# A change to a kernel

A Trainium2 kernel in raw Bass. Each change is traced through the code before it is run; then its result is given, and at the end why.

## The inputs

From the reference program:

~~~python
kernel_name = 'mk_adaln_d2_jaxref_r8_8c3f34'
~~~

The reference program's inputs, by name, type and shape:

~~~text
L0_attn_x: float32 [1, 2048, 128]
L0_attn_Wq: float32 [128, 128]
L0_attn_bq: float32 [128]
L0_attn_Wk: float32 [128, 128]
L0_attn_bk: float32 [128]
L0_attn_Wv: float32 [128, 128]
L0_attn_bv: float32 [128]
L0_ffn_cn_w1: float32 [128, 128]
L0_ffn_cn_b1: float32 [128]
L0_ffn_cn_w2: float32 [128, 64]
L0_ffn_cn_b2: float32 [64]
L0_ffn_cn_w3: float32 [64, 32]
L0_ffn_cn_b3: float32 [32]
L0_ffn_cn_w4: float32 [32, 1]
L0_ffn_cn_b4: float32 [1]
L0_ffn_gc_w1: float32 [128, 64]
L0_ffn_gc_b1: float32 [64]
L0_ffn_gc_w2: float32 [64, 32]
L0_ffn_gc_b2: float32 [32]
L0_ffn_gc_w3: float32 [32, 1]
L0_ffn_gc_b3: float32 [1]
L0_ffn_adaptive_range: float32 [1]
L0_c: float32 [1, 128]
L0_wmod: float32 [128, 768]
L1_attn_W_qkv: float32 [128, 384]
L1_attn_b_qkv: float32 [384]
L1_attn_W_proj: float32 [128, 128]
L1_attn_b_proj: float32 [128]
L1_ffn_w_router: float32 [8, 128]
L1_ffn_w_fc: float32 [8, 64, 128]
L1_ffn_w_proj: float32 [8, 128, 64]
L1_c: float32 [1, 128]
L1_wmod: float32 [128, 768]
~~~

## The kernel

This version passes the check below. Parts that the changes do not touch are left out, as marked.

~~~python
from contextlib import ExitStack
import concourse.bass as bass
from concourse import mybir
P = 128
C = 512
TPC = C // P
ALU = mybir.AluOpType
ACT = mybir.ActivationFunctionType
AX = mybir.AxisListType
F32 = mybir.dt.float32
BF16 = mybir.dt.bfloat16
LN_EPS = 1e-5
GATE_FLOOR = 0.25
MASKED = -1e30
CYCLES = 3
HEAD_DIM_L1 = 8
EXPERTS = 8
BAND_EDGES = (-2.1972245773362196, -1.0986122886681098, 1.7346010553881064, 2.9444389791664403)
BAND_STEPS = (2.0, 7.0, 2.5)
BAND_BASE = 6.0
BAND_UNIT = 0.1
def build(nc, x, Wq, bq, Wk, bk, Wv, bv, cn_w1, cn_b1, cn_w2, cn_b2, cn_w3, cn_b3, cn_w4, cn_b4,
          gc_w1, gc_b1, gc_w2, gc_b2, gc_w3, gc_b3, adaptive_range, c0, wmod0,
          W_qkv, b_qkv, W_proj, b_proj, w_router, w_fc, w_proj, c1, wmod1, out):
    _, S, D = x.shape
    T = S // P
    G = S // C
# ... lines 28 to 31 left out
    with ExitStack() as ctx:
        def sb(name, shape, dt=F32):
            return ctx.enter_context(nc.sbuf_tensor(name, shape, dt))
        def sem(name):
            return ctx.enter_context(nc.semaphore(name))
        xres = sb("xres", [P, T, D])
        ybuf = sb("ybuf", [P, 3, S])
        yT = ybuf[:, 0, :]
        yT_last = ybuf[:, 2, :]
# ... lines 41 to 44 left out
        ident = sb("ident", [P, P])
# ... lines 46 to 73 left out
        gb0_diag = sb("gb0_diag", [P, P])
# ... lines 75 to 101 left out
        cpl_a = sb("cpl_a", [P, 1])
        cpl_b = sb("cpl_b", [P, 1])
# ... lines 104 to 119 left out
        st = sb("st", [P, 4 * T, 6])
# ... lines 121 to 123 left out
        nrm = sb("nrm", [P, G, TPC, P])
# ... lines 125 to 135 left out
        mult = sb("mult", [P, S], BF16)
# ... lines 137 to 144 left out
        vT = qT
        q1T = qT
        a1 = scores[:, 0, :].rearrange("p (r u t) -> p r u t", r=2, u=2)
        th = scores[:, 1, :].rearrange("p (r u t) -> p r u t", r=2, u=2)
        cpl = band[:, 0:2, :].rearrange("p b t -> p (b t)").bitcast(F32).rearrange("p (r u t) -> p r u t", r=2, u=2)
        gain = band[:, 2:4, :].rearrange("p b t -> p (b t)").bitcast(F32).rearrange("p (r u t) -> p r u t", r=2, u=2)
# ... lines 151 to 165 left out
        sc4 = ctx.enter_context(nc.psum_tensor("sc4", [P, 4, C], F32))
        turn2 = ctx.enter_context(nc.psum_tensor("turn2", [P, 2, C], F32))
        b6 = ctx.enter_context(nc.psum_tensor("b6", [P, C], F32))
        b7 = ctx.enter_context(nc.psum_tensor("b7", [P, C], F32))
        bank = [sc4[:, i, :] for i in range(4)] + [turn2[:, i, :] for i in range(2)] + [b6[:, :], b7[:, :]]
# ... lines 171 to 195 left out
        dve_chain = sem("dve_chain")
# ... lines 197 to 199 left out
        stats_ready = sem("stats_ready")
        rstd_ready = sem("rstd_ready")
        norm_ready = sem("norm_ready")
# ... lines 203 to 218 left out
        h2_psum = [sem(f"h2_psum{r}") for r in range(2)]
        h2_ready = [sem(f"h2_ready{r}") for r in range(2)]
        h3_psum = [sem(f"h3_psum{r}") for r in range(2)]
        h3_ready = [sem(f"h3_ready{r}") for r in range(2)]
        z_psum = [sem(f"z_psum{r}") for r in range(2)]
        th_ready = [sem(f"th_ready{r}") for r in range(2)]
        y_ready = [sem(f"y_ready{r}") for r in range(2)]
        tw_psum = sem("tw_psum")
        tw_ready = sem("tw_ready")
        ctx_ready = sem("ctx_ready")
        gc_psum = sem("gc_psum")
        gc_ready = sem("gc_ready")
        gain_ready = sem("gain_ready")
        ffnT_psum = sem("ffnT_psum")
        q1_ready = sem("q1_ready")
        bn_done = sem("bn_done")
        s1_psum = sem("s1_psum")
        s1_ready = sem("s1_ready")
        signs_ready = sem("signs_ready")
        max1_ready = sem("max1_ready")
        bands_done = sem("bands_done")
        exp1_done = sem("exp1_done")
        p1T_psum = sem("p1T_psum")
        p1T_ready = sem("p1T_ready")
        attn1_psum = sem("attn1_psum")
# ... lines 244 to 256 left out
        def nchunks(i):
            return (i + TPC) // TPC
        def first_chunk(i):
            return sum(nchunks(j) for j in range(i))
        def width(i, c):
            return min(C, (i + 1) * P - c * C)
        SRING = 4
        REST = ((0, 3), (0, 4), (0, 5), (1, 0), (1, 1), (1, 3), (1, 4))
        KV_JOBS = (("k", 0, 2), ("v", 0, 3), ("q", 0, 0), ("k", 1, 1), ("v", 1, 2), ("k", 2, 3), ("k", 3, 4),
                   ("v", 2, 5), ("v", 3, 4), ("q", 1, 7), ("q", 2, 6), ("q", 3, 7))
        HALF = 2 * C
        HALVES = S // HALF
        TWIST_BANK = (6, 5, 7, 1)
        CONTEXT_BANK = 7
        FFN_OUT_BANK = (0, 1, 4, 5)
        LAST_LN_BANK = [bank[b] for b in (0, 2, 3, 7)]
        LOGIT_BANK = 1
        FC_BANK = (2, 3, 6)
        OUT_BANK = (4, 7)
        PICK_BANK = (0, 5)
        ONEHOT_PARTS = ((0, 8), (8, 12), (12, 16))
        def onehot_psum(h):
            a, b = ONEHOT_PARTS[h]
            at = (0, 2 * P, 2 * P)[h]
            return oh_ps[min(h, 1)][0:EXPERTS, at:at + (b - a) * P]
        QKV_JOBS = 4 * G
        def chunk_of(r, u):
            return 2 * (1 - r) + u
        def tiles_ahead(i):
            if i + 2 < 2 * TPC:
                return [i + 2]
            return [i + 1] if 2 * TPC <= i + 1 < T else []
        SIDE_STEPS = QKV_JOBS + G - 1 - 5
        def side_bank(j):
            return bank[4 + j] if j < 4 else bank[4]
        x_t = x.rearrange("a (t p) d -> p (a t) d", p=P)
        out_t = out.rearrange("a (t p) d -> p (a t) d", p=P)
        def col(w):
            return w.rearrange("(p a) -> p a", a=1)
# ... lines 296 to 334 left out
        FFN_LOADS = 19
        @block.gpsimd
        def _(pool):
# ... lines 338 to 354 left out
            def ln_rstd(ph, g):
                n = ph * G + g
                s = slice(n * TPC, (n + 1) * TPC)
                pool.wait_ge(stats_ready, n + 1)
                pool.tensor_scalar(veps[:, s], mv[:, s, 1], LN_EPS, None, ALU.add).then_inc(pool_chain, 1)
                pool.wait_ge(pool_chain, n + (3 if ph == 0 else 4))
                pool.tensor_tensor(rstd[:, s], veps[:, s], neghalf[:, :], ALU.pow).then_inc(rstd_ready, 1)
            for g in range(G):
# ... lines 363 to 378 left out
            for g in range(G):
                pool.wait_ge(norm_ready, g + 1)
                pool.tensor_tensor(xres[:, g * TPC:(g + 1) * TPC, :], xres[:, g * TPC:(g + 1) * TPC, :],
                                   add0_row[:, :].unsqueeze(1).to_broadcast([P, TPC, P]),
                                   ALU.add).then_inc(res_biased, 1)
            for g in range(G):
                ln_rstd(1, g)
            for g in range(G):
                ln_rstd(2, g)
            def place_query(j, u):
                pool.tensor_copy(qbuf[:, u, :], q1T[:, bass.ds(j * P, P)]).then_inc(q1_ready, 1)
            def next_query(j, u):
                pool.wait_ge(s1_psum, (j - 1) * HALVES)
                place_query(j, u)
            def last_rstd(g):
                s = slice(3 * T, 3 * T + TPC)
                pool.wait_ge(stats_ready, g + (3 * G + 1))
                pool.tensor_tensor(veps[:, s], mv[:, s, 1], epsilon[:, :], ALU.add).then_inc(pool_chain, 1)
                pool.wait_ge(pool_chain, g + (3 * G + 4))
                pool.tensor_tensor(rstd[:, s], veps[:, s], neghalf[:, :], ALU.pow).then_inc(rstd_ready, 1)
                pool.tensor_copy(xres[:, bass.ds(g * TPC, TPC), :], attended[:, :, :]).then_inc(res_biased, 1)
            pool.wait_ge(kv_ready, 3)
            place_query(0, 0)
            place_query(1, 1)
            pool.wait_ge(wvp_ready, 1)
            for g in range(G):
                pool.wait_ge(norm_ready, 2 * G + g + 1)
                pool.tensor_tensor(xres[:, g * TPC:(g + 1) * TPC, :], xres[:, g * TPC:(g + 1) * TPC, :],
                                   add1_row[:, :].unsqueeze(1).to_broadcast([P, TPC, P]),
                                   ALU.add).then_inc(res_biased, 1)
            def negate_max(j, u):
                pool.wait_ge(max1_ready, j + 1)
                pool.tensor_tensor(negmax1[:, u:u + 1], max1[:, u:u + 1], minus_unit[:, :], ALU.mult)\
                  .then_inc(bands_done, 1)
            next_query(2, 0)
            negate_max(0, 0)
            next_query(3, 1)
            negate_max(1, 1)
            pool.wait_ge(kv_ready, len(KV_JOBS))
# ... lines 418 to 433 left out
        def _(act):
# ... lines 435 to 441 left out
            act.wait_ge(ld_c, 32)
            nc.scalar.activation(tanh_c[:, :], c_col[:, :], ACT.Tanh, scale=0.5).then_inc(tanh_c_ready, 1)
            act.wait_ge(w0T_psum, 1)
            nc.scalar.activation(wqkvT0[:, 0:2, :], bank[0].rearrange("p (n e) -> p n e", n=4)[:, 0:2, :],
                                 ACT.Copy).then_inc(w0T_ready, 1)
            def affine(dst, g, src, layer, shift, scale):
                return nc.scalar.activation(dst[:, g * C:(g + 1) * C], src, ACT.Identity,
                                            bias=modc[:, layer, shift:shift + 1],
                                            scale=modp[:, layer, scale:scale + 1])
            def fetch_side(j):
# ... lines 452 to 463 left out
                else:
                    ins = nc.scalar.activation(kT[:, g * C:(g + 1) * C], src, ACT.Identity, bias=bqk0[:, 1:2])
                ins.then_inc(side_ready, 1)
            act.wait_ge(mod_ready, 1)
            for j in range(4):
                fetch_side(j)
            def exp_tile(i):
                act.wait_ge(negmax_ready, i + 1)
                if i >= 3:
                    act.wait_ge(attn_psum, i - 2)
                for c in range(nchunks(i)):
                    w = width(i, c)
                    nc.scalar.activation(probs0[i % 3][:, c * C:c * C + w],
                                         bank[(first_chunk(i) + c) % SRING][:, 0:w], ACT.Exp,
                                         bias=negmax[:, i:i + 1],
                                         accum_out=rs[:, i, c:c + 1]).then_inc(exp_done, 1)
# ... lines 480 to 492 left out
            def fetch_twisted(k):
                act.wait_ge(tw_psum, k + 1)
                nc.scalar.activation(vT[:, k * C:(k + 1) * C], bank[TWIST_BANK[k]], ACT.Copy).then_inc(tw_ready, 1)
            def gelu1(r, u, cyc):
                act.wait_ge(h1_psum[r], cyc * 2 + (u + 1))
                nc.scalar.activation(a1[:, r, u, :], bank[2 * r + u], ACT.Gelu, bias=cb1[:, :])\
                  .then_inc(h1_ready[r], 1)
            def gelu2(r, cyc):
                act.wait_ge(h2_psum[r], cyc + 1)
                nc.scalar.activation(a2[:, r, :], bank[4 + r], ACT.Gelu, bias=cb2[:, :]).then_inc(h2_ready[r], 1)
            def gelu3(r, cyc):
                act.wait_ge(h3_psum[r], cyc + 1)
                nc.scalar.activation(a3[:, r, :], bank[4 + r][0:2 * H3, :], ACT.Gelu, bias=cb3[:, :])\
                  .then_inc(h3_ready[r], 1)
            def tanh_z(r, cyc):
                for u in range(2):
                    act.wait_ge(z_psum[r], cyc * 2 + (u + 1))
                    nc.scalar.activation(th[:, r, u, :], bank[(6, 2)[r] + u], ACT.Tanh, bias=cb4h[:, :], scale=0.5)\
                  .then_inc(th_ready[r], 1)
            fetch_twisted(0)
            fetch_twisted(1)
# ... lines 514 to 530 left out
            def cycle_act(cyc):
                gelu3(1, cyc)
                gelu2(0, cyc)
                tanh_z(1, cyc)
                gelu3(0, cyc)
                tanh_z(0, cyc)
            with act.Fori(0, CYCLES - 1) as cyc:
                cycle_act(cyc)
                for r, u in ((1, 0), (1, 1), (0, 0)):
                    gelu1(r, u, cyc + 1)
                gelu2(1, cyc + 1)
                gelu1(0, 1, cyc + 1)
            cycle_act(CYCLES - 1)
            nc.scalar.activation(warm[:, :], ones[:, 0:1], ACT.Exp)
            def fetch_scores(j, u, h):
                act.wait_ge(s1_psum, j * HALVES + (h + 1))
                nc.scalar.activation(scores[:, u, h * HALF:(h + 1) * HALF], sc4[:, 2 * h:2 * h + 2, :]
                                     .rearrange("p b t -> p (b t)"), ACT.Copy).then_inc(s1_ready, 1)
            def sign_part(u, edge, a, b):
                return nc.scalar.activation(sign[:, u, edge, a:b], scores[:, u, a:b], ACT.Sign,
                                            bias=edge_bias[:, edge:edge + 1], scale=SCALE1)
            def first_norm_affine(g):
                act.wait_ge(lnT_psum, g + 1)
                affine(hT, g, bank[6 + g % 2], 1, 0, 1).then_inc(lnT_ready, 1)
            def fetch_kv(n):
                what, g, b = KV_JOBS[n]
                act.wait_ge(kv_psum, n + 1)
                if what == "v":
                    ins = nc.scalar.activation(v[:, g * TPC:(g + 1) * TPC, :],
                                               bank[b].rearrange("p (t e) -> p t e", t=TPC), ACT.Copy)
                else:
                    ins = nc.scalar.activation((q1T if what == "q" else kT)[:, g * C:(g + 1) * C], bank[b],
                                               ACT.Identity, bias=bqkv1[:, "qk".index(what):"qk".index(what) + 1])
                ins.then_inc(kv_ready, 1)
            first_norm_affine(0)
            for n in range(3):
                fetch_kv(n)
            first_norm_affine(1)
            fetch_kv(3)
            fetch_kv(4)
            first_norm_affine(2)
            first_norm_affine(3)
            fetch_scores(0, 0, 0)
            fetch_kv(5)
            fetch_kv(6)
            fetch_scores(0, 0, 1)
            for n in range(7, 11):
                fetch_kv(n)
            def exponentiate(j, u):
                act.wait_ge(bands_done, j + 1)
                nc.scalar.activation(probs[:, u, :], probs[:, u, :], ACT.Exp, bias=negmax1[:, u:u + 1],
                                     scale=BAND_UNIT * SCALE1, accum_out=rsum1[:, u:u + 1]).then_inc(exp1_done, 1)
            def attend_act(j, u, scores_too=True, meanwhile=((), ()), exp=True):
                if exp:
                    exponentiate(j, u)
# ... lines 586 to 598 left out
                if scores_too:
                    ins.then_inc(signs_ready, 1)
            for h in range(HALVES):
                fetch_scores(1, 1, h)
# ... lines 603 to 612 left out
            def last_affine(g):
                act.wait_ge(lnT_psum, G + g + 1)
                affine(hT, g, LAST_LN_BANK[g], 1, 3, 4).then_inc(lnT_ready, 1)
            def relu(n):
                act.wait_ge(fc_psum, n + 1)
                nc.scalar.activation(relu_h[n % 3], bank[FC_BANK[n % 3]], ACT.Relu).then_inc(relu_ready, 1)
            def fetch_onehot(h):
                a, b = ONEHOT_PARTS[h]
                act.wait_ge(ohT_psum, h + 1)
                nc.scalar.activation(ohT[:, a * P:b * P], onehot_psum(h), ACT.Copy).then_inc(ohT_ready, 1)
            attend_act(T - 4, 0)
            attend_act(T - 3, 1)
# ... lines 625 to 630 left out
            def square(n):
                act.wait_ge(picked_ready, n + 1)
                if n >= 2 * TPC:
                    act.wait_ge(moe_psum, n - 2 * TPC + 1)
                nc.scalar.activation(act2[:, n // TPC % 2, n % TPC, :], picked[n % 3], ACT.Square, scale=0.5)\
                  .then_inc(act_ready, 1)
# ... lines 637 to 647 left out
        def _(dve):
            links = [0]
            def link(ins):
                links[0] += 1
                ins.then_inc(dve_chain, 1)
                dve.wait_ge(dve_chain, links[0])
            def nrm_free(n):
                if n < G:
                    dve.wait_ge(side_psum, 4 * n + 1)
                elif n < 2 * G:
                    dve.wait_ge(side_psum, QKV_JOBS + n - G + 1)
                else:
                    dve.wait_ge(lnT_psum, n - 2 * G + 1)
            def ln_stats(n, g):
                for t in range(TPC):
                    last = nc.vector.bn_stats(st[:, n * TPC + t, :], xres[:, g * TPC + t, :])
                link(last)
                for t in range(TPC):
                    last = nc.vector.bn_aggr(mv[:, n * TPC + t, :], st[:, n * TPC + t, :])
                last.then_inc(stats_ready, 1)
            def ln_norm(n, g):
                dve.wait_ge(rstd_ready, n + 1)
                if n >= G:
                    nrm_free(n - G)
                for t in range(TPC):
                    k = n * TPC + t
                    last = nc.vector.tensor_scalar(nrm[:, n % G, t, :], xres[:, g * TPC + t, :],
                                                   mv[:, k, 0:1], rstd[:, k:k + 1], ALU.subtract, ALU.mult)
                last.then_inc(norm_ready, 1)
            dve.wait_ge(ld_x[0], 16)
            ln_stats(0, 0)
            ln_norm(0, 0)
            dve.wait_ge(tanh_c_ready, 1)
            dve.wait_ge(ident_ready, 1)
            link(nc.vector.scalar_tensor_tensor(out=silu_col[:, :], in0=tanh_c[:, :], scalar=1.0,
                                                in1=c_col[:, :], op0=ALU.add, op1=ALU.mult))
            for n in range(2):
                last = nc.vector.tensor_scalar(silu_b[:, n, :], ones[:, :], silu_col[:, n:n + 1], 0.5,
                                               ALU.mult, ALU.mult)
            last.then_inc(silu_ready, 1)
            def gate(out, sgn, mag, src, done=None):
                link(nc.vector.tensor_scalar(sgn, src, 0.0, 2.0, ALU.is_ge, ALU.mult))
                link(nc.vector.scalar_tensor_tensor(out=mag, in0=sgn, scalar=-1.0, in1=src,
                                                    op0=ALU.add, op1=ALU.mult))
                link(nc.vector.tensor_scalar(mag, mag, GATE_FLOOR, None, ALU.max))
                last = nc.vector.scalar_tensor_tensor(out=out, in0=sgn, scalar=-1.0, in1=mag,
                                                      op0=ALU.add, op1=ALU.mult)
                if done is None:
                    link(last)
                else:
                    last.then_inc(done, 1)
# ... lines 699 to 701 left out
            nc.vector.tensor_copy(modc[:, 0, 0:2], bank[1][:, 0:2])
            nc.vector.tensor_scalar(modp[:, 0, 0:2], bank[1][:, 0:2], 1.0, None, ALU.add).then_inc(mod_ready, 1)
            dve.wait_ge(w0T_ready, 1)
            link(nc.vector.tensor_copy(wvT0_raw[:, :], bank[0][:, 2 * P:3 * P]))
# ... lines 706 to 715 left out
            def other_modulation():
                dve.wait_ge(mod_fetched, 1)
                for dst, one in ((modc, 0.0), (modp, 1.0)):
                    nc.vector.tensor_scalar(dst[:, 0, 3:6], mod_raw[:, 0, 0:3], one, None, ALU.add)
                    nc.vector.tensor_scalar(dst[:, 1, 0:2], mod_raw[:, 0, 3:5], one, None, ALU.add)
                    nc.vector.tensor_scalar(dst[:, 1, 3:5], mod_raw[:, 0, 5:7], one, None, ALU.add)
                gate(gb0_col[:, :], gcol_sign[:, :], gcol_mag[:, :], mod_raw[:, 0, 2:3])
                nc.vector.tensor_scalar(gb0_diag[:, :], ident[:, :], gb0_col[:, :], None, ALU.mult)
                gate(gate_row[:, 1:3, :], gate_sign[:, 1:3, :], gate_mag[:, 1:3, :],
                     mod_raw[:, 1:3, :], mod_ready)
            def net_weights():
                dve.wait_ge(ld_ffn0, 16 * FFN_LOADS)
                nc.vector.tensor_scalar(w4b[:, :], ones[0:2 * H3, :], w4s[:, :], None, ALU.mult)
                nc.vector.tensor_scalar(g3b[:, :], ones[0:H3, :], g3s[:, :], None, ALU.mult)
                nc.vector.tensor_scalar(cb4h[:, :], cb4[:, :], 0.5, None, ALU.mult)
                nc.vector.tensor_scalar(gb3h[:, :], gb3s[:, :], 0.5, None, ALU.mult)
                nc.vector.tensor_scalar(cpl_b[:, :], arange[:, :], 0.3, None, ALU.mult)
                dve.wait_ge(ld_l1, 96)
                nc.vector.tensor_scalar(bv1_b[:, :], ones[:, :], bqkv1[:, 2:3], None, ALU.mult)\
                  .then_inc(ffn_w_ready, 1)
            def later_weights():
                nc.vector.tensor_copy(wfcT[:, :, :], bank[0].rearrange("p (c e) -> p c e", c=TPC))
                nc.vector.tensor_tensor(wpr[:, :, :], bank[1].rearrange("p (c e) -> p c e", c=TPC),
                                        gate_row[:, 2, :].unsqueeze(1).to_broadcast([P, TPC, P]), ALU.mult)\
                  .then_inc(wmoe_ready, 1)
            def row_max(i):
                n = nchunks(i)
                for c in range(n):
                    q = first_chunk(i) + c
                    dve.wait_ge(score_psum, q + 1)
                    last = nc.vector.tensor_reduce((negmax[:, i:i + 1] if n == 1 else mx[:, i, c:c + 1]),
                                                   bank[q % SRING][:, 0:width(i, c)], AX.X, ALU.max, negate=(n == 1))
                if n > 1:
                    link(last)
                    last = nc.vector.tensor_reduce(negmax[:, i:i + 1], mx[:, i, 0:n], AX.X, ALU.max, negate=True)
                last.then_inc(negmax_ready, 1)
            def fetch_pT(i, c):
                q = first_chunk(i) + c
                n = width(i, c) // P
                dve.wait_ge(pT_psum, q + 1)
                nc.vector.tensor_copy(pT[:, q % 2, 0:n, :],
                                      bank[5 + q % 2][:, 0:n * P].rearrange("p (t q) -> p t q", t=n))\
                  .then_inc(pT_ready, 1)
            def context_part(k):
                dve.wait_ge(side_ready, QKV_JOBS + k + 1)
                nc.vector.reduce_sum(ctx_parts[:, k:k + 1], yT[:, k * C:(k + 1) * C], AX.X)\
                  .then_inc(y_ready[1 - k // 2], 1)
            row_max(0)
            row_max(1)
            for i in range(T):
# ... lines 766 to 793 left out
                nc.vector.scalar_tensor_tensor(out=xres[:, i, :], in0=bank[7][:, 0:P], scalar=rinv[:, i:i + 1],
                                               in1=xres[:, i, :], op0=ALU.mult, op1=ALU.add).then_inc(attn_added, 1)
                if i % TPC == TPC - 1:
                    dve.wait_ge(attn_added, i + 1)
# ... lines 798 to 803 left out
            link(nc.vector.reduce_sum(ctx_sum[:, :], ctx_parts[:, :], AX.X))
            nc.vector.tensor_scalar(ctx_mean[:, :], ctx_sum[:, :], 1.0 / S, None, ALU.mult).then_inc(ctx_ready, 1)
            dve.wait_ge(wvp_psum, 1)
            nc.vector.tensor_tensor(wvp1[:, :], bank[4][:, 0:P], gate_row[:, 1, :], ALU.mult)
# ... lines 808 to 815 left out
            dve.wait_ge(tw_ready, G)
            def coupling(r, u, cyc):
                dve.wait_ge(th_ready[r], cyc * 2 + (u + 1))
                nc.vector.tensor_scalar(cpl[:, r, u, :], th[:, r, u, :], cpl_b[:, :], cpl_a[:, :],
                                        ALU.mult, ALU.add).then_inc(dve_chain, 1)
            def state(i, k):
                return ybuf[:, bass.ds(i, 1), k * C:(k + 1) * C].rearrange("p a t -> p (a t)")
            def couple(r, cyc, at):
                for u in range(2):
                    k = chunk_of(r, u)
                    coupling(r, u, cyc)
                    dve.wait_ge(dve_chain, at + (2 * u + 1))
                    nc.vector.tensor_tensor(gain[:, r, u, :], cpl[:, r, u, :], vT[:, k * C:(k + 1) * C], ALU.mult)\
                      .then_inc(dve_chain, 1)
                    dve.wait_ge(dve_chain, at + (2 * u + 2))
                    nc.vector.tensor_tensor(state(cyc + 1, k), state(cyc, k), gain[:, r, u, :], ALU.add)\
                      .then_inc(y_ready[r], 1)
            def lose(r, cyc, at):
                for u in range(2):
                    ins = nc.vector.tensor_tensor(loss[:, r, u, :], cpl[:, r, u, :], state(cyc, chunk_of(r, u)),
                                                  ALU.mult)
                ins.then_inc(dve_chain, 1)
                dve.wait_ge(dve_chain, at)
                for u in range(2):
                    k = chunk_of(r, u)
                    vs = vT[:, k * C:(k + 1) * C]
                    ins = nc.vector.tensor_tensor(vs, vs, loss[:, r, u, :], ALU.subtract)
                ins.then_inc(dve_chain, 1)
            with dve.Fori(0, CYCLES - 1) as cyc:
                couple(1, cyc, cyc * 12 + base)
                couple(0, cyc, cyc * 12 + (base + 4))
                lose(1, cyc, cyc * 12 + (base + 9))
                lose(0, cyc, cyc * 12 + (base + 11))
            links[0] = base + 12 * (CYCLES - 1)
            def last_gain(g):
                r, u = 1 - g // 2, g % 2
                coupling(r, u, CYCLES - 1)
                links[0] += 1
                dve.wait_ge(dve_chain, links[0])
                ins = nc.vector.tensor_tensor(gain[:, r, u, :], cpl[:, r, u, :], vT[:, g * C:(g + 1) * C], ALU.mult)
                if g < 2:
                    link(ins)
                    ys = yT_last[:, g * C:(g + 1) * C]
                    ins = nc.vector.tensor_tensor(ys, ys, gain[:, r, u, :], ALU.add)
                ins.then_inc(gain_ready, 1)
            def add_ffn(g):
                dve.wait_ge(ffnT_psum, g + 1)
                xs = xres[:, g * TPC:(g + 1) * TPC, :]
                link(nc.vector.tensor_tensor(xs, xs, bank[FFN_OUT_BANK[g]].rearrange("p (t e) -> p t e", t=TPC),
                                             ALU.add))
                ln_stats(2 * G + g, g)
            last_gain(0)
            last_gain(1)
            add_ffn(0)
            for g in range(1, G):
                if g + 1 < G:
                    last_gain(g + 1)
                add_ffn(g)
                ln_norm(2 * G + g - 1, g - 1)
            ln_norm(3 * G - 1, G - 1)
            BLINKS = 4
            def lower_bands(u, a, b):
                for k in range(2):
                    last = nc.vector.tensor_scalar(band[:, k, a:b], scores[:, u, a:b], BAND_EDGES[k] / SCALE1,
                                                   BAND_STEPS[k], ALU.is_ge, ALU.mult)
                return last
            def upper_steps(u, a, b):
                for k in range(2):
                    nc.vector.tensor_scalar(sign[:, u, k, a:b], scores[:, u, a:b], BAND_EDGES[2 + k] / SCALE1,
                                            2 * BAND_STEPS[2], ALU.is_ge, ALU.mult)
            def bands(j, slot, at, i=None, t=None, g=None):
                u = slot % 2
                s = scores[:, u, :]
                first = type(j) is int and j == 0
                if first:
                    for h in range(HALVES):
                        dve.wait_ge(s1_ready, h + 1)
                        upper_steps(u, h * HALF, (h + 1) * HALF)
                        last = lower_bands(u, h * HALF, (h + 1) * HALF)
                    last.then_inc(dve_chain, 1)
                else:
                    dve.wait_ge(s1_ready, j * HALVES + HALVES)
                    lower_bands(u, 0, S).then_inc(dve_chain, 1)
                if t == 0:
                    dve.wait_ge(res_biased, g + 2 * G)
                    dve.wait_ge(norm_ready, g + 3 * G)
                if i is not None:
                    add_attention(i, t)
                dve.wait_ge(dve_chain, at + 1)
                nc.vector.tensor_tensor(band_sum[:, 0, :], band[:, 0, :], band[:, 1, :], ALU.add)
                if i is not None:
                    dve.wait_ge(attn1_added, i + 1)
                    nc.vector.bn_stats(st[:, 3 * T + t, :], attended[:, t, :]).then_inc(bn_done, 1)
                if not first:
                    dve.wait_ge(signs_ready, j)
                nc.vector.tensor_tensor(band[:, 2, :], sign[:, u, 0, :], sign[:, u, 1, :], ALU.add)\
                  .then_inc(dve_chain, 1)
                dve.wait_ge(dve_chain, at + 2)
                if i is not None:
                    dve.wait_ge(bn_done, i + 1)
                step, start = (1.0, BAND_BASE - 2 * BAND_STEPS[2]) if first else (BAND_STEPS[2], BAND_BASE)
                nc.vector.tensor_scalar(band_sum[:, 1, :], band[:, 2, :], step, start,
                                        ALU.mult, ALU.add).then_inc(dve_chain, 1)
                if i is not None:
                    last = nc.vector.bn_aggr(mv[:, 3 * T + t, :], st[:, 3 * T + t, :])
                    if t == TPC - 1:
                        last.then_inc(stats_ready, 1)
                dve.wait_ge(dve_chain, at + 3)
                nc.vector.tensor_tensor(mult[:, :], band_sum[:, 0, :], band_sum[:, 1, :], ALU.add)\
                  .then_inc(dve_chain, 1)
                dve.wait_ge(dve_chain, at + 4)
                if not first:
                    dve.wait_ge(exp1_done, j)
# ... lines 929 to 933 left out
            def add_attention(i, t):
                dve.wait_ge(attn1_psum, i + 1)
                nc.vector.scalar_tensor_tensor(out=attended[:, t, :], in0=bank[6 + t % 2][:, 0:P],
                                               scalar=rinv1[:, t:t + 1],
                                               in1=xres[:, bass.ds(i, 1), :].rearrange("p a d -> p (a d)"),
                                               op0=ALU.mult, op1=ALU.add).then_inc(attn1_added, 1)
            def last_norm(g):
                dve.wait_ge(rstd_ready, g + (3 * G + 1))
                for t in range(TPC):
                    k = 3 * T + t
                    last = nc.vector.tensor_scalar(nrm[:, bass.ds(g, 1), t, :].rearrange("p a d -> p (a d)"),
                                                   attended[:, t, :], mv[:, k, 0:1], rstd[:, k:k + 1],
                                                   ALU.subtract, ALU.mult)
                last.then_inc(norm_ready, 1)
# ... lines 948 to 960 left out
            def lrelu_double(n):
                dve.wait_ge(relu_ready, n + 1)
                link(nc.vector.tensor_tensor(lrelu2[n % 2], bank[FC_BANK[n % 3]], relu_h[n % 3], ALU.add))
# ... lines 964 to 976 left out
            def pick_rows(n):
                dve.wait_ge(mask_psum, n + 1)
                if n >= 3:
                    dve.wait_ge(act_ready, n - 2)
                nc.vector.tensor_tensor(picked[n % 3], lrelu2[n % 2], bank[PICK_BANK[n % 2]], ALU.mult)\
                  .then_inc(picked_ready, 1)
# ... lines 983 to 990 left out
            def last_stats():
                add_attention(T - 1, TPC - 1)
                dve.wait_ge(attn1_added, T)
                for t in range(1, TPC):
                    last = nc.vector.bn_stats(st[:, 3 * T + t, :], attended[:, t, :])
                last.then_inc(bn_done, 1)
                dve.wait_ge(bn_done, T - 2)
                for t in range(1, TPC):
                    last = nc.vector.bn_aggr(mv[:, 3 * T + t, :], st[:, 3 * T + t, :])
                last.then_inc(stats_ready, 1)
            def add_experts(g):
                dve.wait_ge(moe_psum, (g + 1) * TPC)
                dve.wait_ge(res_biased, 3 * G)
                xs = xres[:, g * TPC:(g + 1) * TPC, :]
                nc.vector.tensor_tensor(xs, xs, bank[OUT_BANK[g % 2]].rearrange("p (t e) -> p t e", t=TPC), ALU.add)\
                  .then_inc(out_ready, 1)
# ... lines 1007 to 1023 left out
        def _(pe):
            mm = nc.tensor.matmul
            tr = nc.tensor.transpose
            def mod_column(dst, n, j):
                return mm(dst, wmod[:, n, j * P:(j + 1) * P], silu_b[:, n, 0:1], start=True, stop=True)
            def mod_row(dst, n, j):
                return mm(dst, silu_b[:, n, :], wmod[:, n, j * P:(j + 1) * P], start=True, stop=True)
# ... lines 1031 to 1040 left out
            def ln_transpose(n, dst):
                pe.wait_ge(norm_ready, n + 1)
                for t in range(TPC):
                    last = tr(dst[:, t * P:(t + 1) * P], nrm[:, n % G, t, :], ident[:, :])
                return last
# ... lines 1046 to 1067 left out
            def mod_rest():
                pe.wait_ge(ld_wmod[1], 16)
                pe.wait_ge(ld_wmod[2], 16)
                for k, (n, j) in enumerate(REST):
                    mod_column(bank[7][:, k:k + 1], n, j)
                mod_row(bank[7][:, P:2 * P], 1, 2)
                mod_row(bank[7][:, 2 * P:3 * P], 1, 5).then_inc(mod_psum, 1)
            def score_chunks(i):
                for c in range(nchunks(i)):
                    q = first_chunk(i) + c
                    w = width(i, c)
                    if q >= SRING:
                        pe.wait_ge(exp_done, q - SRING + 1)
                    diagonal = c == nchunks(i) - 1
                    last = mm(bank[q % SRING][:, 0:w], qT[:, i * P:(i + 1) * P], kT[:, c * C:c * C + w],
                              start=True, stop=not diagonal)
                    if diagonal:
                        last = mm(bank[q % SRING][:, w - P:w], identb[:, :], causal[:, :], start=False, stop=True)
                    last.then_inc(score_psum, 1)
            def transpose_probs(i, c):
                q = first_chunk(i) + c
                pe.wait_ge(exp_done, q + 1)
                if q >= 2:
                    pe.wait_ge(pT_ready, q - 1)
                for b in range(width(i, c) // P):
                    last = tr(bank[5 + q % 2][:, b * P:(b + 1) * P],
                              probs0[i % 3][:, c * C + b * P:c * C + (b + 1) * P], ident[:, :])
                last.then_inc(pT_psum, 1)
            def weigh_values(i, c):
                q = first_chunk(i) + c
                pe.wait_ge(pT_ready, q + 1)
                if c == 0 and i == 0:
                    pe.wait_ge(mod_fetched, 1)
                if c == 0 and i >= 1:
                    pe.wait_ge(attn_added, i)
                for b in range(width(i, c) // P):
                    k = c * TPC + b
                    last = mm(bank[7][:, 0:P], pT[:, q % 2, b, :], v[:, k, :], start=(k == 0), stop=(k == i))
                if c == nchunks(i) - 1:
                    last.then_inc(attn_psum, 1)
            def later_weights():
                pe.wait_ge(ld_l1, 96)
                pe.wait_ge(ld_moe, 96)
                for c in range(TPC):
                    tr(bank[0][:, c * P:(c + 1) * P], wfc_raw[:, c, :], ident[:, :])
                    tr(bank[1][:, c * P:(c + 1) * P],
                       wpr_raw[:, 2 * c:2 * c + 2, :].rearrange("p u h -> p (u h)"), ident[:, :])
                tr(bank[2][:, 0:P], wqkv1[:, 2, :], ident[:, :])
                tr(bank[2][:, P:P + EXPERTS], wr_raw[:, :], ident[0:EXPERTS, 0:EXPERTS]).then_inc(w1T_psum, 1)
# ... lines 1117 to 1138 left out
            def layer1(r, u, cyc):
                k = chunk_of(r, u)
                pe.wait_ge(y_ready[r], cyc * 2 + (u + 1))
                mm(bank[2 * r + u], w1s[:, :],
                   ybuf[:, bass.ds(cyc, 1), k * C:(k + 1) * C].rearrange("p a t -> p (a t)"),
                   start=True, stop=True).then_inc(h1_psum[r], 1)
            def twisted(k):
                mm(bank[TWIST_BANK[k]], twist[:, :], yT[:, k * C:(k + 1) * C], start=True, stop=True)\
                  .then_inc(tw_psum, 1)
# ... lines 1148 to 1159 left out
            def layer2(r, cyc):
                for u in range(2):
                    pe.wait_ge(h1_ready[r], cyc * 2 + (u + 1))
                    last = mm(bank[4 + r][u * H2:(u + 1) * H2, :], w2s[:, :], a1[:, r, u, :], start=True, stop=True)
                last.then_inc(h2_psum[r], 1)
            def layer3(r, cyc):
                pe.wait_ge(h2_ready[r], cyc + 1)
                mm(bank[4 + r][0:2 * H3, :], w3s[:, :], a2[:, r, :], start=True, stop=True).then_inc(h3_psum[r], 1)
            def layer4(r, cyc):
                pe.wait_ge(h3_ready[r], cyc + 1)
                for u in range(2):
                    mm(bank[(6, 2)[r] + u], w4b[u * H3:(u + 1) * H3, :], a3[u * H3:(u + 1) * H3, r, :],
                       start=True, stop=True).then_inc(z_psum[r], 1)
            def context_layer(k):
                pe.wait_ge(*((ctx_ready, 1) if k == 0 else (gc_ready, k)))
                w, a, m = ((g1s, ctx_mean, H2), (g2s, g_a1, H3), (g3b, g_a2, P))[k]
                mm(bank[CONTEXT_BANK][0:m, 0:1], w[:, :], a[:, :], start=True, stop=True).then_inc(gc_psum, 1)
            pe.wait_ge(tw_ready, G - 1)
            layer2(1, 0)
# ... lines 1179 to 1182 left out
            mm(bank[4][:, 0:P], wvT1[:, :], wproj1[:, :], start=True, stop=True)
            mm(bank[4][:, P:2 * P], bv1_b[:, :], wproj1[:, :], start=True, stop=True).then_inc(wvp_psum, 1)
            context_layer(2)
            pe.wait_ge(wvp_ready, 1)
            with pe.Fori(0, CYCLES - 1) as cyc:
                layer3(1, cyc)
                layer2(0, cyc)
                layer4(1, cyc)
                layer3(0, cyc)
                layer4(0, cyc)
                for r, u in ((1, 0), (1, 1), (0, 0)):
                    layer1(r, u, cyc + 1)
                layer2(1, cyc + 1)
                layer1(0, 1, cyc + 1)
            def output(g):
                r, u = 1 - g // 2, g % 2
                pe.wait_ge(gain_ready, g + 1)
                for t in range(TPC):
                    dst = bank[FFN_OUT_BANK[g]][:, t * P:(t + 1) * P]
                    last = mm(dst, yT_last[:, g * C + t * P:g * C + (t + 1) * P], gb0_diag[:, :], start=True, stop=(g < 2))
                    if g >= 2:
                        last = mm(dst, gain[:, r, u, t * P:(t + 1) * P], gb0_diag[:, :], start=False, stop=True)
                last.then_inc(ffnT_psum, 1)
            layer3(1, CYCLES - 1)
            layer2(0, CYCLES - 1)
            layer4(1, CYCLES - 1)
            layer3(0, CYCLES - 1)
            layer4(0, CYCLES - 1)
            output(0)
            output(1)
            output(2)
            def features(dst, g, n):
                return mm(dst, wqkv1[:, n, :], hT[:, g * C:(g + 1) * C], start=True, stop=True)
            def kv_job(n):
                what, g, b = KV_JOBS[n]
                before = [m for m in range(n) if KV_JOBS[m][2] == b]
                if before:
                    pe.wait_ge(kv_ready, before[-1] + 1)
                pe.wait_ge(lnT_ready, g + 1)
                if what == "v":
                    for t in range(TPC):
                        last = mm(bank[b][:, t * P:(t + 1) * P], hT[:, g * C + t * P:g * C + (t + 1) * P],
                                  wvp1[:, :], start=True, stop=True)
                else:
                    last = features(bank[b], g, "qk".index(what))
                last.then_inc(kv_psum, 1)
            def first_norm(g):
                if g >= 2:
                    pe.wait_ge(lnT_ready, g - 1)
                ln_transpose(2 * G + g, bank[6 + g % 2]).then_inc(lnT_psum, 1)
            def early_scores(h, n):
                pe.wait_ge(kv_ready, n)
                for c in range(2 * h, 2 * h + 2):
                    last = mm(bank[c], qbuf[:, 0, :], kT[:, c * C:(c + 1) * C], start=True, stop=True)
                last.then_inc(s1_psum, 1)
            pe.wait_ge(th_ready[0], 2 * CYCLES)
            pe.wait_ge(th_ready[1], 2 * CYCLES)
            first_norm(0)
            output(3)
            for n in range(3):
                kv_job(n)
            first_norm(1)
            kv_job(3)
            kv_job(4)
            first_norm(2)
            first_norm(3)
            pe.wait_ge(q1_ready, 1)
            early_scores(0, 4)
            kv_job(5)
            kv_job(6)
            early_scores(1, 7)
            kv_job(7)
            kv_job(8)
            def score_tile(j, u):
                pe.wait_ge(q1_ready, j + 1)
                for h in range(HALVES):
                    pe.wait_ge(s1_ready, (j - 1) * HALVES + (h + 1))
                    for c in range(2 * h, 2 * h + 2):
                        last = mm(bank[c], qbuf[:, u, :], kT[:, c * C:(c + 1) * C], start=True, stop=True)
                    last.then_inc(s1_psum, 1)
            def turn(j, u, h, first=False):
                if h == 0:
                    pe.wait_ge(exp1_done, j + 1)
                if not (first and h == 0):
                    pe.wait_ge(p1T_ready, j * HALVES + h)
                for k in range(HALF // P):
                    last = tr(turn2[:, k // TPC, k % TPC * P:(k % TPC + 1) * P],
                              probs[:, u, h * HALF + k * P:h * HALF + (k + 1) * P], ident[:, :])
                last.then_inc(p1T_psum, 1)
            def weigh(j, u, h, early=False):
                if h == 0 and not early:
                    pe.wait_ge(attn1_added, j - 1)
                pe.wait_ge(p1T_ready, j * HALVES + (h + 1))
                for k in range(h * HALF // P, (h + 1) * HALF // P):
                    last = mm(bank[6 + u][:, 0:P], pT[:, k // TPC, k % TPC, :], v[:, k, :],
                              start=(k == 0), stop=(k == T - 1))
                if h == 1:
                    last.then_inc(attn1_psum, 1)
            def attend(j, u, start=False, early=False, meanwhile=None):
                turn(j, u, 0, first=start)
                if not start:
                    weigh(j - 1, 1 - u, 1)
                if meanwhile:
                    meanwhile()
                turn(j, u, 1)
                weigh(j, u, 0, early)
# ... lines 1289 to 1300 left out
            def logits(g):
                pe.wait_ge(lnT_ready, G + g + 1)
                for t in range(TPC):
                    k = g * TPC + t
                    last = mm(bank[LOGIT_BANK][:, k * EXPERTS:(k + 1) * EXPERTS], hT[:, k * P:(k + 1) * P], wrT[:, :],
                              start=True, stop=True)
                return last
            def expand(n):
                g, c = n // TPC, n % TPC
                if n >= 3:
                    pe.wait_ge(picked_ready, n - 2)
                mm(bank[FC_BANK[n % 3]], wfcT[:, c, :], hT[:, g * C:(g + 1) * C], start=True, stop=True).then_inc(fc_psum, 1)
            def pick(n):
                g, c = n // TPC, n % TPC
                if n >= 2:
                    pe.wait_ge(picked_ready, n - 1)
                mm(bank[PICK_BANK[n % 2]], expert_sel[:, c, :, :].rearrange("p u h -> p (u h)"),
                   ohT[:, g * C:(g + 1) * C], start=True, stop=True).then_inc(mask_psum, 1)
            def contract(n):
                g, c = n // TPC, n % TPC
                pe.wait_ge(act_ready, n + 1)
                if c == 0 and g >= 2:
                    pe.wait_ge(out_ready, g - 1)
                for t in range(TPC):
                    last = mm(bank[OUT_BANK[g % 2]][:, t * P:(t + 1) * P], act2[:, g % 2, c, t * P:(t + 1) * P],
                              wpr[:, c, :], start=(c == 0 and t == 0),
                              stop=(c == TPC - 1 and t == TPC - 1))
                last.then_inc(moe_psum, 1)
            def turn_onehot(h):
                a, b = ONEHOT_PARTS[h]
                pe.wait_ge(onehot_ready, 1 if h < 2 else 2)
                for t in range(a, b):
                    last = tr(onehot_psum(h)[:, (t - a) * P:(t - a + 1) * P], onehot[:, t, :], identb[:, :])
                last.then_inc(ohT_psum, 1)
            def first_logits():
                logits(0)
# ... lines 1337 to 1359 left out
            N = G * TPC
# ... lines 1361 to 1377 left out
_INS = ['L0_attn_x', 'L0_attn_Wq', 'L0_attn_bq', 'L0_attn_Wk', 'L0_attn_bk', 'L0_attn_Wv', 'L0_attn_bv',
# ... lines 1379 to 1383 left out
def kernel(**inputs):
# ... lines 1385 to 1389 left out
    for name in _INS:
        a = np.ascontiguousarray(inputs[name])
        arrays[f"in_{name}"] = a
        args.append(nc.dram_tensor(f"in_{name}", a.shape, mybir.dt.from_np(a.dtype), kind="ExternalInput").ap())
    shape = inputs['L0_attn_x'].shape
    args.append(nc.dram_tensor("out", shape, F32, kind="ExternalOutput").ap())
# ... lines 1396 to 1399 left out
~~~

## The check

Each version is built for the chip and then run in the instruction-level simulator with its race detector on. The run must end, and the outputs must be finite and agree with the reference within bounds. A version can fail by a data race, a semaphore race, a deadlock, NaN or inf, wrong values, a read of memory that it has not written, or a refusal by the build. The simulator fills memory that was never written with NaN and refuses most reads of bytes that still belong to an earlier tile. The race detector takes semaphore waits and drains, with what follows from them, as order. Queue order serves between TensorE's matmuls and transposes, except in the row-tile case below; on another engine it does not order a compute instruction's write after an earlier compute instruction's read, whatever the distance. It also counts as data races, when nothing orders them, two engines on one PSUM bank and 32-partition quadrant, reads included; two matmuls from different row tiles of one tiling mode into one bank and quadrant; and two Pool instructions in which different Q7 cores both read or both write the same 16 partitions, the cores being counted from each operand's start partition. A wait on an engine's compute instruction covers its earlier compute instructions. Most reads of SBUF or PSUM bytes last written under another tensor's name are refused, padding included.

## Change 1, to the kernel above

~~~diff
--- before.py
+++ after.py
@@ -228,6 +228,8 @@
         ctx_ready = sem("ctx_ready")
         gc_psum = sem("gc_psum")
         gc_ready = sem("gc_ready")
+        cpl_ready = sem("cpl_ready")
+        res_saved = sem("res_saved")
         gain_ready = sem("gain_ready")
         ffnT_psum = sem("ffnT_psum")
         q1_ready = sem("q1_ready")
@@ -541,6 +543,15 @@
                 gelu2(1, cyc + 1)
                 gelu1(0, 1, cyc + 1)
             cycle_act(CYCLES - 1)
+            for u in range(2):
+                act.wait_ge(th_ready[0], 2 * (CYCLES - 1) + (u + 1))
+                nc.scalar.activation(th[:, 0, u, :], th[:, 0, u, :], ACT.Identity, bias=cpl_a[:, :],
+                                     scale=cpl_b[:, :]).then_inc(cpl_ready, 1)
+            def save_residual(g):
+                act.wait_ge(stats_ready, 2 * G + g + 1)
+                nc.scalar.activation(xres[:, g * TPC:(g + 1) * TPC, :],
+                                     bank[FFN_OUT_BANK[g]].rearrange("p (t e) -> p t e", t=TPC),
+                                     ACT.Copy).then_inc(res_saved, 1)
             nc.scalar.activation(warm[:, :], ones[:, 0:1], ACT.Exp)
             def fetch_scores(j, u, h):
                 act.wait_ge(s1_psum, j * HALVES + (h + 1))
@@ -562,10 +573,14 @@
                     ins = nc.scalar.activation((q1T if what == "q" else kT)[:, g * C:(g + 1) * C], bank[b],
                                                ACT.Identity, bias=bqkv1[:, "qk".index(what):"qk".index(what) + 1])
                 ins.then_inc(kv_ready, 1)
+            save_residual(0)
+            save_residual(1)
             first_norm_affine(0)
+            save_residual(2)
             for n in range(3):
                 fetch_kv(n)
             first_norm_affine(1)
+            save_residual(3)
             fetch_kv(3)
             fetch_kv(4)
             first_norm_affine(2)
@@ -658,9 +673,10 @@
                     dve.wait_ge(side_psum, QKV_JOBS + n - G + 1)
                 else:
                     dve.wait_ge(lnT_psum, n - 2 * G + 1)
-            def ln_stats(n, g):
+            def ln_stats(n, g, src=None):
                 for t in range(TPC):
-                    last = nc.vector.bn_stats(st[:, n * TPC + t, :], xres[:, g * TPC + t, :])
+                    last = nc.vector.bn_stats(st[:, n * TPC + t, :],
+                                              xres[:, g * TPC + t, :] if src is None else src[:, t, :])
                 link(last)
                 for t in range(TPC):
                     last = nc.vector.bn_aggr(mv[:, n * TPC + t, :], st[:, n * TPC + t, :])
@@ -849,30 +865,29 @@
             links[0] = base + 12 * (CYCLES - 1)
             def last_gain(g):
                 r, u = 1 - g // 2, g % 2
-                coupling(r, u, CYCLES - 1)
-                links[0] += 1
-                dve.wait_ge(dve_chain, links[0])
-                ins = nc.vector.tensor_tensor(gain[:, r, u, :], cpl[:, r, u, :], vT[:, g * C:(g + 1) * C], ALU.mult)
                 if g < 2:
-                    link(ins)
-                    ys = yT_last[:, g * C:(g + 1) * C]
-                    ins = nc.vector.tensor_tensor(ys, ys, gain[:, r, u, :], ALU.add)
-                ins.then_inc(gain_ready, 1)
-            def add_ffn(g):
+                    coupling(r, u, CYCLES - 1)
+                    links[0] += 1
+                    dve.wait_ge(dve_chain, links[0])
+                else:
+                    dve.wait_ge(cpl_ready, g - 1)
+                nc.vector.tensor_tensor(gain[:, r, u, :], (cpl if g < 2 else th)[:, r, u, :],
+                                        vT[:, g * C:(g + 1) * C], ALU.mult).then_inc(gain_ready, 1)
+            def residual_stats(g):
                 dve.wait_ge(ffnT_psum, g + 1)
-                xs = xres[:, g * TPC:(g + 1) * TPC, :]
-                link(nc.vector.tensor_tensor(xs, xs, bank[FFN_OUT_BANK[g]].rearrange("p (t e) -> p t e", t=TPC),
-                                             ALU.add))
-                ln_stats(2 * G + g, g)
+                ln_stats(2 * G + g, g, bank[FFN_OUT_BANK[g]].rearrange("p (t e) -> p t e", t=TPC))
+            def residual_norm(g):
+                dve.wait_ge(res_saved, g + 1)
+                ln_norm(2 * G + g, g)
             last_gain(0)
             last_gain(1)
-            add_ffn(0)
+            residual_stats(0)
             for g in range(1, G):
                 if g + 1 < G:
                     last_gain(g + 1)
-                add_ffn(g)
-                ln_norm(2 * G + g - 1, g - 1)
-            ln_norm(3 * G - 1, G - 1)
+                residual_stats(g)
+                residual_norm(g - 1)
+            residual_norm(G - 1)
             BLINKS = 4
             def lower_bands(u, a, b):
                 for k in range(2):
@@ -1194,23 +1209,30 @@
                     layer1(r, u, cyc + 1)
                 layer2(1, cyc + 1)
                 layer1(0, 1, cyc + 1)
-            def output(g):
+            def output_state(g):
+                for t in range(TPC):
+                    dst = bank[FFN_OUT_BANK[g]][:, t * P:(t + 1) * P]
+                    mm(dst, ident[:, :], xres[:, g * TPC + t, :], start=(t == 0), stop=False)
+                    mm(dst, yT_last[:, g * C + t * P:g * C + (t + 1) * P], gb0_diag[:, :], start=False, stop=False)
+            def output_gain(g):
                 r, u = 1 - g // 2, g % 2
                 pe.wait_ge(gain_ready, g + 1)
                 for t in range(TPC):
-                    dst = bank[FFN_OUT_BANK[g]][:, t * P:(t + 1) * P]
-                    last = mm(dst, yT_last[:, g * C + t * P:g * C + (t + 1) * P], gb0_diag[:, :], start=True, stop=(g < 2))
-                    if g >= 2:
-                        last = mm(dst, gain[:, r, u, t * P:(t + 1) * P], gb0_diag[:, :], start=False, stop=True)
+                    last = mm(bank[FFN_OUT_BANK[g]][:, t * P:(t + 1) * P], gain[:, r, u, t * P:(t + 1) * P],
+                              gb0_diag[:, :], start=False, stop=(t == TPC - 1))
                 last.then_inc(ffnT_psum, 1)
             layer3(1, CYCLES - 1)
             layer2(0, CYCLES - 1)
             layer4(1, CYCLES - 1)
             layer3(0, CYCLES - 1)
             layer4(0, CYCLES - 1)
-            output(0)
-            output(1)
-            output(2)
+            output_state(0)
+            output_gain(0)
+            output_state(1)
+            output_gain(1)
+            output_state(2)
+            output_state(3)
+            output_gain(2)
             def features(dst, g, n):
                 return mm(dst, wqkv1[:, n, :], hT[:, g * C:(g + 1) * C], start=True, stop=True)
             def kv_job(n):
@@ -1238,7 +1260,7 @@
             pe.wait_ge(th_ready[0], 2 * CYCLES)
             pe.wait_ge(th_ready[1], 2 * CYCLES)
             first_norm(0)
-            output(3)
+            output_gain(3)
             for n in range(3):
                 kv_job(n)
             first_norm(1)
~~~

### Trace

1. The hunks, in order.
- Semaphores `cpl_ready` and `res_saved` are added.
- ScalarE: two in-place Identity activations on `th[:, 0, u, :]` (scale `cpl_b`, bias `cpl_a`). `save_residual(g)` copies `bank[FFN_OUT_BANK[g]]` into `xres` chunk g.
- ScalarE order: `save_residual` 0, 1, 2, 3 are placed among `first_norm_affine` and `fetch_kv`.
- `ln_stats` takes an optional PSUM source.
- VectorE: `last_gain` only forms `gain`. `add_ffn` becomes `residual_stats` (reads the bank) and `residual_norm` (waits `res_saved`).
- TensorE: `output` splits into `output_state` (no wait; reads `xres`, `yT_last`) and `output_gain` (waits `gain_ready`).
- `output(3)` becomes `output_gain(3)`.

2. Numbers. `chunk_of` spans 0..3 and `KV_JOBS` has g up to 3, so G = 4, S = 2048, T = 16, TPC = 4. `FFN_OUT_BANK` = 0, 1, 4, 5. `chunk_of(1,u)` = u and `chunk_of(0,u)` = 2+u.

3. Values. For g, the bank receives `ident.T @ xres` = xres, then `yT_last.T @ gb0_diag`, then `gain.T @ gb0_diag`. That sum equals the old `xs + bank`. Only t = 0 has `start=True`. The Trainium skill, PSUM — Partial Sum Buffer, states that this clears the written-bits of the whole bank. The identity matmuls for t = 1..3 therefore overwrite, and the later ones add. No other `start=True` may hit the bank before `output_gain`. Banks 4 and 5 open at `output_state(2)` and `output_state(3)`. Between `output_state(3)` and `output_gain(3)` lie `output_gain(2)` (bank 4) and `first_norm(0)` (bank 6). The groups stay intact. For g ≥ 2, `th*cpl_b + cpl_a` on ScalarE matches `coupling`.

4. Is `output_state(0)`'s write to bank 0 ordered after its last reader? The old `gain_ready` wait went away. Bank 0 is read by `gelu1(0,0,2)`, bank 1 by `gelu1(0,1,2)`. `layer2(0,2)` waits `h1_ready[0]` ≥ 5 and 6, which those two activations raise, and it precedes `output_state(0)`. `twisted(3)` also uses bank 1; `fetch_twisted` is earlier on ScalarE and is covered by the same wait. Both banks are free.

5. Banks 4 and 5. Bank 5's last reader is `gelu3(1,2)`, covered by `h3_ready[1]` ≥ 3 in `layer4(1,2)`. Bank 4's is `gelu3(0,2)`, covered by `h3_ready[0]` ≥ 3 in `layer4(0,2)`. Both waits come before `output_state(2)`, so `output_state(3)` may move early.

6. Reads in `output_state`. `yT_last` chunk k is written by `couple(r,1)` as `state(2,k)`, raising `y_ready[r]`. With the two `context_part` increments per r first, `layer1(r,u,2)` waits `y_ready[r]` ≥ 5+u, which is exactly that write. All four `layer1` calls of cycle 2 precede `output_state(0)`. The same wait covers earlier VectorE writes: `gb0_diag` and the attention adds into `xres`. The Pool add of `add0_row` precedes, on Pool, the `rstd_ready` that `ln_norm` of phase 1 waits for; further waits on `res_biased` lie in lines left out. The removed `ys + gain` write means nothing writes `yT_last` afterwards on VectorE.

7. The in-place `th` activation. `tanh_z(0,2)` raises `th_ready[0]` to 5 and 6, and the new waits are 2·2+1 = 5 and 6. Earlier VectorE reads of `th[:,0]` by `coupling(0,u,1)` are ordered through `y_ready[0]` → `layer1` → … → `z_psum[0]`. `cpl_b` comes from `net_weights`, earlier on VectorE and covered by the same chain. The write of `cpl_a` is not printed. The tail of the chain closes with `last_gain(2)` waiting `cpl_ready` ≥ 1 and `last_gain(3)` ≥ 2.

8. `gain[:,0,u]` is now written without the preceding `dve_chain` wait. Its earlier readers are the state adds of `couple(0,1)`. `last_gain(0)` waits `dve_chain` ≥ base+25, raised by a later VectorE instruction, so those readers and `lose`'s writes of `vT` are covered. `links` counts: 2 from `last_gain` plus 4 from `ln_stats`, each matched by one increment. The count is consistent.

9. Who overwrites `th[:,0]` next? `th` aliases `scores[:,1]`, written by `fetch_scores(1,1,h)`. VectorE now reads `th[:,0,1]` in `last_gain(3)`. ScalarE's `save_residual(3)` waits `stats_ready` ≥ 12, raised after `last_gain(3)`, and precedes `fetch_scores`. That wait protects the alias. `fetch_kv(2)` writes `q1T` = `vT` chunk 0 after `save_residual(0)`, which covers `last_gain(0)`; the later q jobs follow `save_residual(3)`.

10. Two engines on one bank. `residual_stats(g)` reads the bank with `bn_stats`, links, then `bn_aggr` raises `stats_ready` to 9+g. `save_residual(g)` waits for 2G+g+1 = 9+g, so ScalarE reads only after VectorE has finished, and after TensorE through `ffnT_psum`. Its write of `xres` chunk g follows TensorE's read of that chunk by the same chain. A float32 PSUM source is a legal single PSUM input for VectorE.

11. Bank reuse after the save. Which wait orders the next matmul after `save_residual`?
- Bank 0: `kv_job(2)` waits `lnT_ready` ≥ 1, from `first_norm_affine(0)`, which follows saves 0 and 1 on ScalarE.
- Bank 1: `kv_job(3)` waits `lnT_ready` ≥ 2, later still.
- Bank 4: `kv_job(6)` waits `lnT_ready` ≥ 4, after save 2.
- Bank 5: `kv_job(7)` follows `kv_job(6)` and that wait, after save 3.
A wait on a ScalarE instruction covers its earlier ones, so all four hold. `kv_job(0)` and `kv_job(1)` write banks 2 and 3, last read by `tanh_z(0,2)` under `th_ready[0]` ≥ 6.

12. `xres` afterwards. `residual_norm(g)` waits `res_saved` ≥ g+1 before `ln_norm` reads. The Pool `add1_row` add waits `norm_ready` ≥ 9+g, after that read and so after the save.

13. Deadlock, run by hand. VectorE: lg0, lg1, rs0, lg2, rs1, rn0, lg3, rs2, rn1, rs3, rn2, rn3. TensorE: os0, og0, os1, og1, os2, os3, og2, `first_norm(0)`, og3, kv 0-2, `first_norm(1)`.
- lg2 and lg3 need `cpl_ready`, raised right after `tanh_z(0,2)`, which needs only `layer4(0,2)`.
- rs0, rs1 follow og0, og1; saves 0 and 1 follow; rn0 gives `norm_ready` 9 and `first_norm(0)` runs.
- og3 needs lg3, which follows rn0. rs2 needs og2, which needed lg2.
- ScalarE: affine 0, save 2 (rs2), `fetch_kv` 0-2, affine 1, save 3.
- rn1 needs save 1 and gives `first_norm(1)`. rs3 needs og3. rn2 needs save 2. rn3 needs save 3, behind affine 1, which needs only rn1.
- `nrm_free(n-G)` waits `side_psum`, long since raised. Pool's `ln_rstd(2,g)` follows `stats_ready` 9+g.
No cycle forms.

14. Semaphore meaning. `cpl_ready` and `res_saved` have one raising engine each, and `gain_ready` still rises once per g. Two more semaphores are small against the 256 that the Trainium skill, Trainium Architecture — The Big Picture, gives per core, of which some are reserved. The residual now passes through a float32 identity matmul; the precision of that pass against the bounds is something the Trainium skill does not say.

15. Weighing. No step reached a fault. Left out: `side_job`, `fetch_side` and the `cpl_a` write. The riskiest new access is the matmul of `kv_job(2)` into bank 0 against ScalarE's `save_residual(0)` read, closed by `pe.wait_ge(lnT_ready, g + 1)` with the save placed before `first_norm_affine(0)`. Next come the unwaited `output_state` reads, closed by `y_ready` in `layer1`. The residual risks are an ordering hidden in unprinted lines and a refusal of the open accumulation groups. The version is expected to pass.

Verdict before the run: it passes the check (chance of passing: 80 in 100).

### Result

The version passed the check.

## Why change 1 passed

A near version failed with a data race:

~~~text
PsumBankConflict: PSUM bank conflict (core 0): Activation READ(sc4) and the earlier DVE READ(sc4) both use PSUM bank 0, partitions 0-31, and nothing orders them: the earlier instruction is DVE instruction #330 and engine Activation is only synchronized with DVE instructions through #324.
Prior Instruction I-1481 : DVE BNStats out=[dt.float32@st_set+210:[[384, 128], [1, 6]]] in=[dt.float32@sc4_set+384:[[2048, 128], [1, 128]]]  update:S[dve_chain]++1
Current Instruction I-559 : ACT Activation wait:S[ffnT_psum]>=1 out=[dt.float32@xres_set:[[2048, 128], [1, 512]]] in=[dt.float32@sc4_set:[[2048, 128], [1, 512]], 0, 1, 0] func=ActivationFunctionType.Copy  update:S[res_saved]++1
~~~

From that version to this one (the hunks that bear on the fault; 2 others are left out):

~~~diff
--- before.py
+++ after.py
@@ -549,5 +549,5 @@
                                      scale=cpl_b[:, :]).then_inc(cpl_ready, 1)
             def save_residual(g):
-                act.wait_ge(ffnT_psum, g + 1)
+                act.wait_ge(stats_ready, 2 * G + g + 1)
                 nc.scalar.activation(xres[:, g * TPC:(g + 1) * TPC, :],
                                      bank[FFN_OUT_BANK[g]].rearrange("p (t e) -> p t e", t=TPC),
@@ -688,6 +688,5 @@
                 for t in range(TPC):
                     k = n * TPC + t
-                    last = nc.vector.tensor_scalar(nrm[:, n % G, t, :],
-                                                   xres[:, g * TPC + t, :] if src is None else src[:, t, :],
+                    last = nc.vector.tensor_scalar(nrm[:, n % G, t, :], xres[:, g * TPC + t, :],
                                                    mv[:, k, 0:1], rstd[:, k:k + 1], ALU.subtract, ALU.mult)
                 last.then_inc(norm_ready, 1)
@@ -875,9 +874,10 @@
                 nc.vector.tensor_tensor(gain[:, r, u, :], (cpl if g < 2 else th)[:, r, u, :],
                                         vT[:, g * C:(g + 1) * C], ALU.mult).then_inc(gain_ready, 1)
-            def residual(g):
-                return bank[FFN_OUT_BANK[g]].rearrange("p (t e) -> p t e", t=TPC)
             def residual_stats(g):
                 dve.wait_ge(ffnT_psum, g + 1)
-                ln_stats(2 * G + g, g, residual(g))
+                ln_stats(2 * G + g, g, bank[FFN_OUT_BANK[g]].rearrange("p (t e) -> p t e", t=TPC))
+            def residual_norm(g):
+                dve.wait_ge(res_saved, g + 1)
+                ln_norm(2 * G + g, g)
             last_gain(0)
             last_gain(1)
@@ -887,6 +887,6 @@
                     last_gain(g + 1)
                 residual_stats(g)
-                ln_norm(2 * G + g - 1, g - 1, residual(g - 1))
-            ln_norm(3 * G - 1, G - 1, residual(G - 1))
+                residual_norm(g - 1)
+            residual_norm(G - 1)
             BLINKS = 4
             def lower_bands(u, a, b):
~~~

The tightest place is `bank[FFN_OUT_BANK[g]]`, which two engines now read: VectorE's `bn_stats` in `residual_stats` and ScalarE's Copy in `save_residual`. The deciding rule is in the check, and the Trainium skill, PSUM — Partial Sum Buffer, agrees with it: two engines on one bank and quadrant collide, even read against read.

The line that keeps the readers apart is `act.wait_ge(stats_ready, 2 * G + g + 1)`, with values 9 to 12. The last `bn_aggr` of `ln_stats(2 * G + g, ...)` raises it, and that wait covers the earlier `bn_stats` reads.

The near version waited on `ffnT_psum`, which orders the Copy after TensorE, not after VectorE's `bn_stats`. VectorE waits on the same count, so both readers were released together. The message names that pair. I-559 is the Copy with `wait:S[ffnT_psum]>=1`. I-1481 is BNStats reading `sc4_set+384` (t = 3, 3·128) into `st_set+210` (row 35 = 8·4+3, times 6), the last statistic of g = 0.

The near version's `ln_norm` also read the bank. Moving only the ScalarE wait would likely have left that read racing the Copy (not run). Here `residual_norm` waits `res_saved` and reads `xres` instead.

On a chip. No chip run of this version is shown, and a pass in the simulator leaves that open.

The trace in hindsight. Step 10 decided it: `stats_ready` at 9+g keeps ScalarE off the bank until `bn_stats` ends. Step 15 ranked `kv_job(2)` as the riskiest access, while the near version's failure lies at step 10's pair.

Step 13 is false in "affine 1, which needs only rn1". On TensorE, `first_norm(1)` also stands behind `output_gain(3)` (`gain_ready` ≥ 4) and `kv_job(0)` (`lnT_ready` ≥ 1). No cycle results.

Step 11 is false in "last read by `tanh_z(0,2)` under `th_ready[0]` ≥ 6". By `bank[(6, 2)[r] + u]`, banks 2 and 3 are read by `tanh_z(1,2)`, and `tanh_z(0,2)` reads banks 6 and 7. `pe.wait_ge(th_ready[1], 2 * CYCLES)` covers those reads of banks 2 and 3, also ahead of `kv_job(0)`, so the ordering holds.

Steps 4 (`fetch_twisted(3)`), 6 (`context_part` calls, "nothing writes `yT_last` afterwards") and 7 (`cpl_a`) rested on left-out lines.

The pass settles, for the simulator only, the identity matmul's precision, the open accumulation groups and the unprinted orderings.

To carry over. When a change gives a PSUM bank a second reading engine, check that one reader waits, directly or through a chain of waits, on a semaphore raised by the other after its last read of that bank. Both waiting on the matmul's semaphore leaves them unordered.
